# A change to a kernel

A Trainium2 kernel in raw Bass. Each change is traced through the code before it is run; then its result is given, and at the end why.

## The kernel

This version passes the check below. Parts that the changes do not touch are left out, as marked.

~~~python
import concourse.bass as bass
from concourse import mybir
from contextlib import ExitStack
def gnn_then_selected_lstm(
    nc: bass.Bass,
    x: bass.AP,
    src_main: bass.AP,
    src_tail: bass.AP,
    dst_main: bass.AP,
    dst_tail: bass.AP,
    ew_main: bass.AP,
    ew_tail: bass.AP,
    scalars: bass.AP,
    w_ih: bass.AP,
    w_hh: bass.AP,
    b_ih: bass.AP,
    b_hh: bass.AP,
    w_sel_state: bass.AP,
    w_sel_x: bass.AP,
    out: bass.AP,
):
    f32, f16, i32, u32 = mybir.dt.float32, mybir.dt.float16, mybir.dt.int32, mybir.dt.uint32
    ALU, ACT, AX = mybir.AluOpType, mybir.ActivationFunctionType, mybir.AxisListType
    P = 128
    N, D = x.shape
    RT = -(-N // P)
    NP = RT * P
    LAST = N - (RT - 1) * P
    KC = D // P
    S = w_sel_x.shape[2]
    G = 4
    SUB = D // P
    EC = src_main.shape[1]
    ET = src_tail.shape[0]
    NQ = 4
    ECP = -(-(EC + 1) // NQ) * NQ
    NN = NP * NP
# ... lines 38 to 48 stand in the diff
    GATE_SCALE = float(2 ** (A + B + 1))
    PIECES = ((0, 2 * P, 0), (2 * P, P, 3 * P), (3 * P, P, 2 * P))
# ... lines 51 to 58 stand in the diff
    with ctx:
        def sb(name, shape, dt, where=ctx):
            return where.enter_context(nc.sbuf_tensor(name, shape, dt))
        def sem(name):
            return ctx.enter_context(nc.semaphore(name))
        ident = sb("ident", [P, P], f32)
        ones = sb("ones", [P, P], f32)
        xT = sb("xT", [P, KC, NP], f32)
# ... lines 67 to 76 left out
        biases = sb("biases", [P, S * G * SUB], f32)
        bias2 = sb("bias2", [P, S * G * SUB], f32)
        gscale = sb("gscale", [P, S * G * SUB], f32)
        wselx = sb("wselx", [P, KC, S], f32)
        wsel = sb("wsel", [P, S, 2 * SUB], f32)
        lx_t = sb("lx_t", [P, RT, S], f32)
# ... lines 83 to 85 left out
        with ExitStack() as graph:
            X = sb("X", [P, RT, D], f32, graph)
            O0 = sb("O0", [P, RT, D], f32, graph)
            O1 = sb("O1", [P, RT, D], f32, graph)
            Adj = sb("Adj", [P, RT, NP], f32, graph)
            Adj1 = sb("Adj1", [P, CW], f32, graph)
            sim = sb("sim", [P, 2, NP], f32, graph)
# ... lines 93 to 114 left out
        M_parts = Adj1[:, 0:RT * NP].bitcast(f16).rearrange("p (a t n) -> p a t n", a=2, t=RT)
        O_parts = [o[:, :, :].bitcast(f16).rearrange("p t (a d) -> p a t d", a=2) for o in (O0, O1)]
        adj_words = Adj[:, :, :].rearrange("p t n -> p (t n)")
        XB = adj_words[:, 0:RT * D].rearrange("p (t d) -> p t d", t=RT)
# ... lines 119 to 128 stand in the diff
        otan = sb("otan", [P, SUB], f32)
        gates = sb("gates", [P, 3 * SUB], f32)
        acts = sb("acts", [P, 4 * SUB], f32)
        cprod = sb("cprod", [P, 2 * SUB], f32)
        osig = sb("osig", [P, SUB], f32)
        tanc = sb("tanc", [P, SUB], f32)
        hfull = sb("hfull", [P, SUB], f32)
        hparts = sb("hparts", [P, SUB, 2], f16)
        lx_now = sb("lx_now", [P, S], f32)
        owsel = sb("owsel", [P, SUB, S], f32)
        wselT = sb("wselT", [P, 2 * SUB, S], f32)
        lmax = sb("lmax", [1, 1], f32)
# ... lines 141 to 153 stand in the diff
        logit_ps = ps[0:1, 1, 0:S]
        unit_ps = ps[:, 3, 0:TB]
        x_in = sem("x_in")
        square_ready = sem("square_ready")
# ... lines 158 to 197 left out
        x1_ready = sem("x1_ready")
        x1_out = sem("x1_out")
        y_ready = sem("y_ready")
        lx_mm = sem("lx_mm")
# ... lines 202 to 220 stand in the diff
        lx_set = sem("lx_set")
        logits_mm = sem("logits_mm")
        lmax_ready = sem("lmax_ready")
# ... lines 224 to 230 stand in the diff
        ogate_mm = sem("ogate_mm")
        oturned = sem("oturned")
        osum_ready = sem("osum_ready")
        otan_ready = sem("otan_ready")
        turned = sem("turned")
        gx_set = sem("gx_set")
        gates_ready = sem("gates_ready")
        acts_ready = sem("acts_ready")
        cprod_ready = sem("cprod_ready")
        osig_ready = sem("osig_ready")
        c_ready = sem("c_ready")
        tanc_ready = sem("tanc_ready")
        h_full = sem("h_full")
        h_high = sem("h_high")
# ... lines 245 to 251 left out
        NTQ = KC * len(TQ)
        block = ctx.enter_context(nc.Block())
        @block.sync
        def _(sp):
            sp.wait_ge(zero_set, 1)
            sp.dma_start(X[:, 0:RT - 1, :], x[0:(RT - 1) * P, :].rearrange("(t p) d -> p t d", p=P)).then_inc(x_in, 16)
            sp.dma_start(X[0:LAST, RT - 1, :], x[(RT - 1) * P:N, :]).then_inc(x_in, 16)
# ... lines 259 to 262 left out
                sp.wait_ge(scattered[b], 16 * EIT * (NQ // 2))
            sp.dma_start(Adj[:, :, :], adj[0][0:NN].rearrange("(t p n) -> p t n", p=P, n=NP)).then_inc(adj_in, 16)
            sp.dma_start(Adj1[:, 0:RT * NP].rearrange("p (t n) -> p t n", t=RT),
                         adj[1][0:NN].rearrange("(t p n) -> p t n", p=P, n=NP)).then_inc(adj_in, 16)
# ... lines 267 to 330 stand in the diff
                    sp.wait_ge(out_sum, SUB * (t - 1))
                sp.dma_start(x1_t[:, b, :], x1_dram[t * P:(t + 1) * P, :]).then_inc(x1_back[b], 16)
            for b in range(2):
                sp.wait_ge(out_done[b], 16 * (RT // 2))
        @block.gpsimd
        def _(pool):
# ... lines 337 to 342 left out
            pool.affine_select(out=ident[:, :], in_=ident[:, :], compare_op=ALU.not_equal, fill=1.0, base=0,
                               pattern=[[-1, P]], channel_multiplier=1).then_inc(masks, 1)
            pool.iota(dump_i[:, :], pattern=[[0, 1]], base=NN, channel_multiplier=1).then_inc(masks, 1)
            last_word = pool.alloc_register("last_word")
            pool.reg_mov(last_word, P * CW - 1)
            pool.wait_ge(adj_zeroed, 32)
            for q in range(NQ):
                pool.sem_inc(places_free[q], 1)
            def scatter(q, n):
                pool.wait_ge(places_ready[q], n)
                pool.wait_ge(edge_out[q], n)
                pool.sem_inc(scatter_seen, 1)
                pool.indirect_dma_start(
                    out=adj[q % 2].rearrange("(n a) -> n a", a=1),
                    out_offset=bass.IndirectOffsetOnAxis(ap=where_[:, q, :], axis=0),
                    in_=total[:, q, :], in_offset=None, compute_op=ALU.add,
                    bounds_check=last_word, oob_is_err=True).then_inc(scattered[q % 2], 16)
            def landed(q, n16):
                pool.wait_ge(scattered[q % 2], n16)
                pool.sem_inc(places_free[q], 1)
            scatter(0, 1)
            scatter(1, 1)
            landed(0, 16)
            scatter(2, 1)
            landed(1, 16)
            scatter(3, 1)
            landed(2, 32)
            with pool.Fori(1, EIT) as i:
# ... lines 371 to 375 left out
                landed(3, before)
                scatter(1, n)
                landed(0, first)
                scatter(2, n)
                landed(1, first)
                scatter(3, n)
                landed(2, second)
            landed(3, 32 * EIT)
# ... lines 384 to 391 left out
            with pool.Fori(0, ITERS // 2) as i:
# ... lines 393 to 395 left out
            for b in range(WB):
                pool.sem_inc(whh_low[b], 1)
            with pool.Fori(0, WIT) as i:
                n = pool.snap(i + 1)
                for b in range(WB):
                    j = 2 * (b % 2)
                    chunk = bass.ds(i * (WB // 2) + b // 2, 1)
                    pool.wait_ge(whh_high[b], n)
                    for first, size, to in PIECES:
                        part = pool.tensor_tensor(WH[:, chunk, 1, j:j + 2, to:to + size].rearrange("p a j n -> p (a j) n"),
                                                  wst[:, b, :, first:first + size],
# ... lines 407 to 422 stand in the diff
            def link(ins):
                chain[0] += 1
                ins.then_inc(a, 1)
                act.wait_ge(a, chain[0])
            act.dma_start(scal[:, :], scalars).then_inc(small_in, 16)
            act.dma_start(biases[:, :], b_ih).then_inc(small_in, 16)
# ... lines 429 to 437 left out
            act.activation(ab[:, 2:3], scal_b[:, 2:3], ACT.Exp, scale=-2.0).then_inc(ab_ready, 1)
# ... lines 439 to 443 left out
            def evacuate_transposes(first):
                for k in range(KC):
                    for q, (r0, m) in enumerate(TQ):
                        i = first + k * len(TQ) + q
                        act.wait_ge(trans_mm, i + 1)
                        act.activation(xT[:, k, r0 * P:(r0 + m) * P], ps[:, i % 8, 0:m * P], ACT.Copy).then_inc(trans_out, 1)
            evacuate_transposes(0)
            act.wait_ge(ab_ready, 3)
            for r in range(RT):
                for c, (c0, m) in enumerate(COLS):
# ... lines 454 to 458 left out
                    act.activation(sim[:, r % 2, c0:c0 + m], ps[:, 2 + 3 * (r % 2) + c, 0:m], ACT.Exp,
                                   scale=ab[:, 3:4]).then_inc(sim_exp, 1)
            for r in range(RT):
                act.wait_ge(m_ready, r + 1)
                act.activation(M_parts[:, 0, r, :], Adj[:, r, :], ACT.Copy).then_inc(m_high, 1)
            def high_part(new, r, n):
                act.wait_ge(t_ready, n)
                act.activation(new[:, 0, r, :], T[:, r, :], ACT.Copy).then_inc(t_high, 1)
            for r in range(RT):
                high_part(O_parts[1], r, r + 1)
            with act.Fori(0, ITERS // 2) as i:
# ... lines 470 to 476 left out
            w_v = w_hh.rearrange("p (c b n) -> p c b n", c=S * KC, b=2)
            def load_half(i, b):
                act.wait_ge(whh_low[b], act.snap(i + 1))
                act.dma_start(wst[:, b, :, :].rearrange("p j n -> p (j n)"),
                              w_v[:, bass.ds(i * (WB // 2) + b // 2, 1), b % 2, :].rearrange("p a n -> p (a n)")).then_inc(whh_in[b], 16)
            def split_halves(i, more):
                for b in range(WB):
                    j = 2 * (b % 2)
                    if b + 2 < WB:
                        load_half(i, b + 2)
                    elif more:
                        load_half(act.snap(i + 1), b + 2 - WB)
                    act.wait_ge(whh_in[b], act.snap(i * 16 + 16))
                    chunk = bass.ds(i * (WB // 2) + b // 2, 1)
                    act.activation(wst[:, b, :, 0:3 * P], wst[:, b, :, 0:3 * P], ACT.Copy, scale=float(2 ** (A - 1))).then_inc(whh_scaled[b], 1)
                    act.activation(wst[:, b, :, 3 * P:D], wst[:, b, :, 3 * P:D], ACT.Copy, scale=float(2 ** A)).then_inc(whh_scaled[b], 1)
                    act.wait_ge(whh_scaled[b], act.snap(i * 2 + 2))
                    for first, size, to in PIECES:
                        part = act.activation(WH[:, chunk, 0, j:j + 2, to:to + size].rearrange("p a j n -> p (a j) n"),
                                              wst[:, b, :, first:first + size], ACT.Copy)
                    part.then_inc(whh_high[b], 1)
            for b in range(2):
                load_half(act.snap(0), b)
            with act.Fori(0, WIT - 1) as i:
# ... lines 501 to 538 stand in the diff
                act.wait_ge(out_sum, SUB * (t + 1))
                act.dma_start(out[t * P:t * P + rows, :], out_t[0:rows, b, :]).then_inc(out_done[b], 16)
        @block.vector
        def _(dve):
            chain = [0]
            def link(ins):
                chain[0] += 1
                ins.then_inc(v, 1)
                dve.wait_ge(v, chain[0])
# ... lines 548 to 550 left out
            dve.memset(ident[:, :], 0.0).then_inc(consts, 1)
# ... lines 552 to 554 left out
            for s in range(S):
                link(dve.memset(ramp[:, s:s + 1], float(S - s)))
            dve.wait_ge(scal_mm, 1)
            dve.tensor_copy(scal_b[:, :], ps[:, 7, 0:3 + S]).then_inc(scal_mm, 1)
# ... lines 559 to 561 left out
            def inverse_root(to):
                roots[0] += 1
                dve.sem_inc(square_ready, 1)
# ... lines 565 to 568 left out
                link(dve.tensor_scalar(newton[:, :], newton[:, :], -0.5, 1.5, ALU.mult, ALU.add))
# ... lines 570 to 603 left out
            with dve.Fori(0, EIT) as i:
# ... lines 605 to 607 left out
                for b in range(NQ):
                    dve.tensor_scalar(kdiag[:, b, :], ident[:, :], kcol[b], None, ALU.mult).then_inc(kd_ready[b], 1)
                for b in range(NQ):
                    dve.wait_ge(kr_ready[b], n)
                    dve.tensor_scalar(same[:, b, :], ps[:, 2 * b, 0:P], kcol[b], None, ALU.is_equal).then_inc(same_ready[b], 1)
# ... lines 613 to 618 left out
                for b in range(NQ):
                    dve.wait_ge(shift_ready[b], n)
                    dve.wait_ge(places_free[b], n)
                    dve.tensor_tensor(where_[:, b, :], shift[:, b:b + 1], kcol[b], ALU.add).then_inc(places_ready[b], 1)
                    dve.wait_ge(total_mm[b], n)
                    dve.tensor_copy(total[:, b, :], ps[:, 2 * b + 1, 0:1]).then_inc(edge_out[b], 1)
            dve.wait_ge(adj_in, 32)
            for r in range(RT):
                dve.tensor_tensor(Adj[:, r, :], Adj[:, r, :], Adj1[:, r * NP:(r + 1) * NP], ALU.add).then_inc(adj_sum, 1)
# ... lines 628 to 647 left out
            for r in range(RT):
                link(dve.tensor_tensor(Adj[:, r, :], Adj[:, r, :], inv_b, ALU.mult))
                blk = Adj[:, r, r * P:(r + 1) * P]
                dve.scalar_tensor_tensor(out=blk, in0=ident[:, :], scalar=adn[:, r:r + 1], in1=blk,
                                         op0=ALU.mult, op1=ALU.add).then_inc(m_ready, 1)
            dve.wait_ge(m_low, RT)
            for r in range(RT):
                dve.tensor_scalar(T[:, r, :], O0[:, r, :], float(2 ** OS), None, ALU.mult).then_inc(t_ready, 1)
            for r in range(RT):
                link(dve.tensor_scalar(XB[:, r, :], O0[:, r, :], bdn[:, r:r + 1], None, ALU.mult))
            dve.sem_inc(prop_ready, 1)
            with dve.Fori(0, ITERS // 2) as i:
                for half in range(2):
                    for r in range(RT):
                        dve.wait_ge(prop_mm, dve.snap(i * (2 * RT) + (half * RT + r + 1)))
                        dve.scalar_tensor_tensor(out=T[:, r, :], in0=ps[:, r % 8, :], scalar=float(2.0 ** -MS), in1=XB[:, r, :],
                                                 op0=ALU.mult, op1=ALU.add).then_inc(t_ready, 1)
            dve.wait_ge(t_ready, (ITERS + 1) * RT)
            for r in range(RT):
                link(dve.scalar_tensor_tensor(out=X[:, r, :], in0=T[:, r, :], scalar=float(2.0 ** -OS), in1=X[:, r, :],
                                              op0=ALU.mult, op1=ALU.add))
            dve.sem_inc(x1_ready, 1)
# ... lines 670 to 675 left out
            bsel = scal_b[:, 3:3 + S].rearrange("p (a s) -> p a s", a=1).broadcast_to([P, RT, S])
            link(dve.tensor_tensor(lx_t[:, :, :], ps[:, 0, 0:RT * S].rearrange("p (t s) -> p t s", s=S), bsel, ALU.add))
            link(dve.memset(lx_t[0:1, 0, :], 0.0))
            link(dve.memset(lx_t[0:1, 0, 0:1], 1.0))
            link(dve.tensor_reduce(lx_m[:, :], lx_t[:, :, :], AX.X, ALU.max))
            link(dve.tensor_tensor(lx_w[:, :, :], lx_t[:, :, :], lx_m[:, :].rearrange("p (t a) -> p t a", a=1).broadcast_to([P, RT, S]), ALU.is_ge))
            link(dve.tensor_tensor(lx_w[:, :, :], lx_w[:, :, :], ramp[:, :].rearrange("p (a s) -> p a s", a=1).broadcast_to([P, RT, S]), ALU.mult))
            dve.tensor_reduce(pick_t[:, :], lx_w[:, :, :], AX.X, ALU.max).then_inc(lx_ready, 1)
            link(dve.tensor_tensor(biases[:, :], biases[:, :], bias2[:, :], ALU.add))
            bv = biases[:, :].rearrange("p (s g c) -> p s g c", s=S, g=G)
            link(dve.tensor_scalar(bv[:, :, 0:3, :], bv[:, :, 0:3, :], GATE_SCALE / 2, None, ALU.mult))
            link(dve.tensor_scalar(bv[:, :, 3:4, :], bv[:, :, 3:4, :], GATE_SCALE, None, ALU.mult))
# ... lines 688 to 711 stand in the diff
            link(dve.memset(lx_now[:, :], 0.0))
            dve.sem_inc(lx_ready, 1)
            link(dve.memset(tanc[:, :], 0.0))
            link(dve.memset(owsel[:, :, :], 0.0))
# ... lines 716 to 722 stand in the diff
                dve.wait_ge(logits_mm, n)
                dve.tensor_reduce(lmax[:, :], logit_ps, AX.X, ALU.max).then_inc(lmax_ready, 1)
                dve.wait_ge(lmax_ready, n)
                dve.scalar_tensor_tensor(out=lmark[:, :], in0=logit_ps, scalar=lmax[:, 0:1], in1=ramp[0:1, :],
                                         op0=ALU.is_ge, op1=ALU.mult).then_inc(lmark_ready, 1)
                dve.wait_ge(lmark_ready, n)
                dve.tensor_reduce(pick[:, :], lmark[:, :], AX.X, ALU.max).then_inc(pick_ready, 1)
            def cell(m):
                dve.wait_ge(guess_mm, m)
                dve.wait_ge(settled, m)
                dve.tensor_reduce(hsum[:, :], gate_ps.rearrange("p (c q) -> p c q", q=32), AX.X, ALU.add,
                                  apply_transpose=True).then_inc(turned, 1)
                dve.wait_ge(turned, m)
                dve.wait_ge(gx_set, m)
                dve.tensor_tensor(gates[:, :], hsum[:, :], gx_now[:, 0:3 * SUB], ALU.add).then_inc(gates_ready, 1)
                dve.wait_ge(ogate_mm, m)
                dve.tensor_reduce(osum[:, 0, :], ogate_ps.rearrange("p (c q) -> p c q", q=32), AX.X, ALU.add,
                                  apply_transpose=True).then_inc(oturned, 1)
                dve.wait_ge(oturned, m)
                dve.tensor_tensor(osum[:, 1, :], osum[:, 0, :], gx_now[:, 3 * SUB:4 * SUB], ALU.add).then_inc(osum_ready, 1)
                dve.wait_ge(acts_ready, m)
                dve.scalar_tensor_tensor(out=cprod[:, :], in0=acts[:, 0:2 * SUB], scalar=1.0, in1=acts[:, 2 * SUB:4 * SUB],
                                         op0=ALU.add, op1=ALU.mult).then_inc(cprod_ready, 1)
                dve.wait_ge(cprod_ready, m)
# ... lines 747 to 756 stand in the diff
                dve.tensor_tensor(hparts[:, :, 0], osig[:, :], tanc[:, :], ALU.mult).then_inc(h_high, 1)
# ... lines 758 to 779 stand in the diff
                b = t % 2
                rows = P if t < RT - 1 else LAST
                if t >= 2:
# ... lines 783 to 785 left out
                x1_v = x1_t[0:rows, b, :].rearrange("p (j s q) -> p s j q", j=4, s=SUB)
                out_v = out_t[0:rows, b, :].rearrange("p (j s q) -> p s j q", j=4, s=SUB)
                for s in range(SUB):
                    dve.scalar_tensor_tensor(out=out_v[:, s, :, :],
                                             in0=ps[0:rows, 2 + b, s * P:(s + 1) * P].rearrange("p (j q) -> p j q", j=4),
                                             scalar=float(2.0 ** -(B + 1)), in1=x1_v[:, s, :, :],
                                             op0=ALU.mult, op1=ALU.add).then_inc(out_sum, 1)
        @block.tensor
        def _(pe):
            pe.wait_ge(consts, 1)
            pe.wait_ge(small_in, 16 * 5)
            nc.tensor.matmul(ps[:, 7, 0:3 + S], ones[0:1, :], scal[0:1, :], start=True, stop=True).then_inc(scal_mm, 1)
            pe.wait_ge(masks, 4)
            pe.wait_ge(scal_mm, 2)
            def transposes(src, first, ready, want):
                for k in range(KC):
                    for q, (r0, m) in enumerate(TQ):
# ... lines 803 to 805 left out
                        for r in range(r0, r0 + m):
                            if k == 0:
                                pe.wait_ge(ready, r + 1)
                            last = nc.tensor.transpose(ps[:, i % 8, (r - r0) * P:(r - r0 + 1) * P],
                                                       src[:, r, k * P:(k + 1) * P], ident[:, :])
                        last.then_inc(trans_mm, 1)
            transposes(O1, 0, xn_ready, 0)
            pe.wait_ge(trans_out, NTQ)
            with pe.Fori(0, EIT) as i:
                n = pe.snap(i + 1)
                for b in range(NQ):
                    pe.wait_ge(kd_ready[b], n)
                    nc.tensor.matmul(ps[:, 2 * b, 0:P], ones[:, :], kdiag[:, b, :], start=True, stop=True).then_inc(kr_ready[b], 1)
                for b in range(NQ):
                    pe.wait_ge(same_ready[b], n)
                    nc.tensor.matmul(ps[:, 2 * b + 1, 0:1], same[:, b, :], ew[:, bass.ds(i * NQ + b, 1)],
# ... lines 822 to 824 left out
            for r in range(RT):
                for c, (c0, m) in enumerate(COLS):
                    if r >= 2:
                        pe.wait_ge(sim_exp, NCH * (r - 2) + c + 1)
                    for k in range(KC):
                        last = nc.tensor.matmul(ps[:, 2 + 3 * (r % 2) + c, 0:m], xT[:, k, r * P:(r + 1) * P],
                                                xT[:, k, c0:c0 + m], start=(k == 0), stop=(k == KC - 1))
                    last.then_inc(sim_mm, 1)
            pe.wait_ge(adj_ready, RT)
            for c, (c0, m) in enumerate(COLS):
                for r in range(RT):
                    last = nc.tensor.matmul(ps[:, c, 0:m], ones[:, :], Adj[:, r, c0:c0 + m], start=(r == 0), stop=(r == RT - 1))
            last.then_inc(deg_mm, 1)
            pe.wait_ge(prop_ready, 1)
            with pe.Fori(0, ITERS // 2) as i:
                for half in range(2):
                    old = O_parts[1 - half]
                    for r in range(RT):
                        pe.wait_ge(t_ready, pe.snap(i * (2 * RT) + (half * RT + r + RT - (1 if r < RT - 8 else 7))))
                        for c in range(RT):
                            if r == 0:
                                pe.wait_ge(t_low, pe.snap(i * (2 * RT) + (half * RT + c + 1)))
                            for m_part, o_part in ((0, 0), (0, 1), (1, 0)):
                                last = nc.tensor.matmul(ps[:, r % 8, :], M_parts[:, m_part, c, r * P:(r + 1) * P], old[:, o_part, c, :],
                                                        start=(c == 0 and m_part + o_part == 0), stop=(c == RT - 1 and m_part == 1))
                        last.then_inc(prop_mm, 1)
            transposes(O1, NTQ, y_ready, 0)
            pe.wait_ge(trans_out, 2 * NTQ)
            pe.sem_inc(graph_free, 1)
            for t in range(RT):
                for k in range(KC):
                    last = nc.tensor.matmul(ps[:, 0, t * S:(t + 1) * S], xT[:, k, t * P:(t + 1) * P], wselx[:, k, :],
# ... lines 857 to 882 stand in the diff
            def cell_products(s, done):
                for k in range(KC):
                    for part in range(2):
                        for j in range(4):
                            last = nc.tensor.matmul(gate_ps[32 * j:32 * j + 2, :], hparts[:, k, :], WH[:, s * KC + k, part, j, 0:3 * P],
                                                    start=(k == 0 and part == 0), stop=(k == KC - 1 and part == 1),
                                                    tile_position=(0, 32 * j))
                last.then_inc(done, 1)
            def output_products(s):
                for k in range(KC):
                    for part in range(2):
                        for j in range(4):
                            last = nc.tensor.matmul(ogate_ps[32 * j:32 * j + 2, :], hparts[:, k, :], WH[:, s * KC + k, part, j, 3 * P:4 * P],
                                                    start=(k == 0 and part == 0), stop=(k == KC - 1 and part == 1),
                                                    tile_position=(0, 32 * j))
                last.then_inc(ogate_mm, 1)
            def of_set(value, work):
                with pe.If_lt(value, 3):
                    with pe.If_lt(value, 2):
                        work(3)
                    with pe.Else():
                        work(2)
                with pe.Else():
                    with pe.If_lt(value, 4):
                        work(1)
                    with pe.Else():
                        work(0)
# ... lines 910 to 917 stand in the diff
                pe.reg_mov(guess, guess_next)
                def guessed(s):
                    logits(n)
                    pe.wait_ge(h_ready, n)
                    cell_products(s, guess_mm)
                    pe.reg_load(guess_next, pick_row[0:1, bass.ds(t + 1, 1)])
                    pe.wait_ge(pick_ready, n)
                    pe.sem_inc(pick_seen, 1)
                    pe.reg_load(chosen, pick[0:1, 0:1])
                    with pe.If_eq(chosen, S - s):
                        pe.sem_inc(settled, 1)
                        output_products(s)
                def repeated(s):
                    cell_products(s, settled)
                    output_products(s)
# ... lines 933 to 963 stand in the diff
                rows = P if t < RT - 1 else LAST
                if t >= 2:
                    pe.wait_ge(out_sum, SUB * (t - 1))
                for s in range(SUB):
                    last = nc.tensor.transpose(ps[0:rows, 2 + t % 2, s * P:(s + 1) * P], hist[:, s, t * P:t * P + rows], ident[:, :])
                last.then_inc(out_mm, 1)
def kernel(**inputs):
# ... lines 971 to 975 left out
    P, D, S = 128, get["x"].shape[1], get["L0_ffn_W_ih"].shape[0]
    edges = get["src"].shape[0]
    main = edges // P * P
    order = [0, 1, 3, 2]
    def cut(a):
        return a[:main].reshape(P, main // P), a[main:].reshape(edges - main, 1)
    def by_unit(a):
        a = a.reshape(S, 4, 4, 4, 32)[::-1, order]
        return a.transpose(2, 4, 0, 1, 3).reshape(P, S * 16)
    whh = get["L0_ffn_W_hh"].reshape(S, 4, 4, P, 4, 4, 32)[:, order]
    whh = whh.transpose(4, 6, 0, 5, 2, 1, 3).reshape(P, S * 4 * 4 * D)
    wih = get["L0_ffn_W_ih"].reshape(S, 4, 4, 4, 32, 4, P)[::-1, order]
    wih = wih.transpose(6, 0, 1, 5, 3, 2, 4).reshape(P, S, 4, 4 * D)
    wsel = get["L0_ffn_W_sel"]
    wsel_h = wsel[:, 0:D].reshape(S, 4, 4, 32).transpose(1, 3, 0, 2).reshape(P, S, 4)
    wsel_c = wsel[:, D:2 * D].reshape(S, 4, 4, 32).transpose(1, 3, 0, 2).reshape(P, S, 4)
# ... lines 992 to 994 left out
    arrays = {
# ... lines 996 to 1000 left out
        "w_ih": wih, "w_hh": whh,
# ... lines 1002 to 1015 left out
~~~

## The check

Each version is built for the chip and then run in the instruction-level simulator with its race detector on. The run must end, and the outputs must be finite and agree with the reference within bounds. A version can fail by a data race, a semaphore race, a deadlock, NaN or inf, wrong values, a read of memory that it has not written, or a refusal by the build. The simulator fills memory that was never written with NaN and refuses most reads of bytes that still belong to an earlier tile. The race detector takes semaphore waits and drains, with what follows from them, as order. Queue order serves between TensorE's matmuls and transposes, except in the row-tile case below; on another engine it does not order a compute instruction's write after an earlier compute instruction's read, whatever the distance. It also counts as data races, when nothing orders them, two engines on one PSUM bank and 32-partition quadrant, reads included; two matmuls from different row tiles of one tiling mode into one bank and quadrant; and two Pool instructions in which different Q7 cores both read or both write the same 16 partitions, the cores being counted from each operand's start partition. A wait on an engine's compute instruction covers its earlier compute instructions. Most reads of SBUF or PSUM bytes last written under another tensor's name are refused, padding included.

## Change 1, to the kernel above

~~~diff
--- before.py
+++ after.py
@@ -38,11 +38,11 @@
     CW = NN // P + 1
     ITERS = 10
     COLS = [(c, min(512, NP - c)) for c in range(0, NP, 512)]
-    TB = 250
+    TB = 64
+    BLOCKS = -(-N // TB)
+    UNITS = S * 4 * 4
     SG = S * G
-    CHUNKS = (N // TB - 1) * SG
-    TG = 25
-    NBLK = N // TG
+    AHEAD = (BLOCKS - 1) * TB
     EPS = 1e-5
     A, B = 11, 13
     MS, OS = 15, 11
@@ -51,8 +51,6 @@
     WB = 4
     WIT = S * KC * 2 // WB
     adj = [nc.dram_tensor(f"adjacency_{b}", (P * CW,), f32, kind="Internal").ap() for b in range(2)]
-    gx_dram = nc.dram_tensor("gate_inputs", (SG, P, N, SUB), f32, kind="Internal").ap()
-    lx_dram = nc.dram_tensor("logit_inputs", (NP, S), f32, kind="Internal").ap()
     pick_dram = nc.dram_tensor("guessed_sets", (NP,), i32, kind="Internal").ap()
     x1_dram = nc.dram_tensor("x1_rows", (NP, D), f32, kind="Internal").ap()
     ctx = ExitStack()
@@ -119,10 +117,12 @@
         T = adj_words[:, RT * D:2 * RT * D].rearrange("p (t d) -> p t d", t=RT)
         inv_b = sim[:, 0, :]
         WH = sb("WH", [P, S * KC, 2, 4, D], f16)
-        with ExitStack() as project:
-            wst = sb("wst", [P, WB, 2, D], f32, project)
-            wih = sb("wih", [P, G, KC, D], f32, project)
-            gstage = sb("gstage", [P, 2, TB, SUB], f32, project)
+        gxb = sb("gxb", [P, 2 * TB, UNITS], f32)
+        wst = gxb[:, TB:2 * TB, :].rearrange("p t c -> p (t c)").rearrange("p (b j n) -> p b j n", b=WB, j=2)
+        wring = sb("wring", [P, SUB, KC, P], f32)
+        wcur = sb("wcur", [P, KC, P], f32)
+        xcur = sb("xcur", [P, KC, TB], f32)
+        ubias = sb("ubias", [P, UNITS], f32)
         gx_now = sb("gx_now", [P, G * SUB], f32)
         hsum = sb("hsum", [P, 3 * SUB], f32)
         osum = sb("osum", [P, 2, SUB], f32)
@@ -141,13 +141,9 @@
         lmark = sb("lmark", [1, S], f32)
         pick = sb("pick", [1, 1], i32)
         hist = xT
-        gblk = sb("gblk", [P, 2, SG, TG, SUB], f32)
-        wih_next = sb("wih_next", [P, SUB, KC, P], f32)
-        gx_next = sb("gx_next", [P, 2, TB, SUB], f32)
-        lx_row = sb("lx_row", [1, NP, S], f32)
         pick_row = sb("pick_row", [1, NP], i32)
-        x1_t = wih_next[:, 0:2, :, :].rearrange("p b k n -> p b (k n)")
-        out_t = wih_next[:, 2:4, :, :].rearrange("p b k n -> p b (k n)")
+        x1_t = wring[:, 0:2, :, :].rearrange("p b k n -> p b (k n)")
+        out_t = wring[:, 2:4, :, :].rearrange("p b k n -> p b (k n)")
         ps = ctx.enter_context(nc.psum_tensor("ps", [P, 8, 512], f32))
         gate_ps = ps[:, 0, 0:3 * P]
         ogate_ps = ps[:, 4, 0:P]
@@ -202,19 +198,18 @@
         lx_ready = sem("lx_ready")
         lx_out = sem("lx_out")
         graph_free = sem("graph_free")
-        wih_in = [sem(f"wih_in{g}") for g in range(G)]
         proj_mm = sem("proj_mm")
         proj_out = sem("proj_out")
-        gx_stored = sem("gx_stored")
         whh_in = [sem(f"whh_in{b}") for b in range(WB)]
         whh_scaled = [sem(f"whh_scaled{b}") for b in range(WB)]
         whh_high = [sem(f"whh_high{b}") for b in range(WB)]
         whh_low = [sem(f"whh_low{b}") for b in range(WB)]
-        wih_next_in = sem("wih_next_in")
+        wring_in = [sem(f"wring_in{u}") for u in range(SUB)]
+        wring_free = sem("wring_free")
+        wcur_set = sem("wcur_set")
         unit_mm = sem("unit_mm")
         unit_out = sem("unit_out")
         rows_in = sem("rows_in")
-        gblk_in = [sem(f"gblk_in{b}") for b in range(2)]
         hist_free = sem("hist_free")
         h_ready = sem("h_ready")
         owsel_ready = sem("owsel_ready")
@@ -224,7 +219,7 @@
         lmark_ready = sem("lmark_ready")
         pick_ready = sem("pick_ready")
         scatter_seen = sem("scatter_seen")
-        stage_seen = sem("stage_seen")
+        pieces_seen = sem("pieces_seen")
         pick_seen = sem("pick_seen")
         guess_mm = sem("guess_mm")
         settled = sem("settled")
@@ -267,64 +262,26 @@
             sp.wait_ge(x1_ready, 1)
             sp.dma_start(x1_dram.rearrange("(t p) d -> p t d", p=P), X[:, :, :]).then_inc(x1_out, 16)
             sp.wait_ge(lx_ready, 1)
-            sp.dma_start(lx_dram.rearrange("(t p) s -> p t s", p=P), lx_t[:, :, :]).then_inc(lx_out, 16)
             sp.dma_start(pick_dram.rearrange("(t p) -> p t", p=P), pick_t[:, :], allow_slow_non_contiguous=True).then_inc(lx_out, 16)
             sp.wait_ge(x1_out, 16)
             sp.wait_ge(graph_free, 1)
-            for g in range(G):
-                sp.dma_start(wih[:, g, :, :].rearrange("p k n -> p (k n)"), w_ih[:, 0, g, :]).then_inc(wih_in[g], 16)
-            row = [0, 1, 3, 2]
-            def store(s, g):
-                taken = sp.snap(s * (G * SUB) + (g * SUB + SUB + 8))
-                landed = sp.snap(s * (16 * G) + (16 * g + 32))
-                chunk = sp.snap(s * G + row[g])
-                sp.wait_ge(proj_out, taken)
-                sp.sem_inc(stage_seen, 1)
-                sp.wait_ge(gx_stored, landed)
-                sp.dma_start(gx_dram[bass.ds(chunk, 1), :, 0:TB, :].rearrange("a p t c -> p (a t c)"),
-                             gstage[:, g % 2, :, :].rearrange("p t c -> p (t c)")).then_inc(gx_stored, 16)
-            with sp.Fori(0, S - 1) as s:
+            w_units = w_ih.rearrange("p s g (k u n) -> p s g k u n", k=KC, u=SUB)
+            order = [0, 1, 3, 2]
+            def load_units(q):
                 for g in range(G):
-                    sp.wait_ge(proj_mm, sp.snap(s * (G * SUB) + (g + 1) * SUB))
-                    sp.dma_start(wih[:, g, :, :].rearrange("p k n -> p (k n)"),
-                                 w_ih[:, bass.ds(s + 1, 1), g, :].rearrange("p a n -> p (a n)")).then_inc(wih_in[g], 16)
-                    store(s, g)
-            for g in range(G):
-                store(sp.snap(S - 1), g)
-            sp.wait_ge(gx_stored, 16 * (SG + 2))
-            sp.wait_ge(lx_out, 32)
-            for b in range(WB):
-                sp.wait_ge(whh_low[b], WIT + 1)
-            sp.dma_start(lx_row[0:1, :, :], lx_dram.rearrange("(a t) s -> a t s", a=1)).then_inc(rows_in, 16)
+                    for u in range(SUB):
+                        sp.wait_ge(wring_free, sp.snap(q * (G * SUB) + (g * SUB + u + 1)))
+                        sp.dma_start(wring[:, u, :, :], w_units[:, bass.ds(q % S, 1), order[g], :, u, :].rearrange("p a k n -> p (a k) n")
+                                     ).then_inc(wring_in[u], 16)
+            with sp.Fori(0, S) as q:
+                load_units(q)
+            sp.wait_ge(lx_out, 16)
             sp.dma_start(pick_row[0:1, :], pick_dram.rearrange("(a t) -> a t", a=1)).then_inc(rows_in, 16)
-            for b in range(2):
-                sp.dma_start(gblk[:, b, :, :, :].rearrange("p s t c -> p s (t c)"),
-                             gx_dram[:, :, b * TG:(b + 1) * TG, :].rearrange("s p t c -> p s (t c)")).then_inc(gblk_in[b], 16)
-            w_units = w_ih.rearrange("p s g (k u n) -> p (s g) k u n", k=KC, u=SUB)
-            def load_unit(c, u):
-                sp.dma_start(wih_next[:, bass.ds(u, 1), :, :].rearrange("p a k n -> p (a k) n"),
-                             w_units[:, bass.ds(c % SG, 1), :, bass.ds(u, 1), :].rearrange("p a k u n -> p (a k) (u n)")
-                             ).then_inc(wih_next_in, 16)
-            def store_chunk(c, c4, g):
-                sp.wait_ge(unit_out, sp.snap(c * SUB + (SUB + 1)))
-                sp.wait_ge(gx_stored, sp.snap(c * 16 + 16 * (SG + 2)))
-                sp.dma_start(gx_dram[bass.ds((c4 % S) * G + row[g], 1), :, bass.ds((c // SG) * TB + TB, TB), :].rearrange("a p t c -> p (a t c)"),
-                             gx_next[:, bass.ds(c % 2, 1), :, :].rearrange("p a t c -> p (a t c)")).then_inc(gx_stored, 16)
+            with sp.Fori(S, BLOCKS * S) as q:
+                load_units(q)
+            sp.wait_ge(wring_free, BLOCKS * UNITS + SUB)
             for u in range(SUB):
-                load_unit(sp.snap(0), u)
-                sp.wait_ge(wih_next_in, 16 * (u + 1))
-            with sp.Fori(0, CHUNKS // G) as c4:
-                for g in range(G):
-                    c = sp.snap(c4 * G + g)
-                    with sp.Fori(0, SUB) as u:
-                        t = sp.snap(c * SUB + u)
-                        sp.wait_ge(unit_mm, sp.snap(t + 1))
-                        sp.wait_ge(wih_next_in, sp.snap(t * 16 + 16 * SUB))
-                        load_unit(sp.snap(c + 1), u)
-                    store_chunk(c, c4, g)
-            sp.wait_ge(unit_mm, CHUNKS * SUB)
-            sp.wait_ge(wih_next_in, 16 * (CHUNKS + 1) * SUB)
-            sp.wait_ge(gx_stored, 16 * (SG + 2 + CHUNKS))
+                sp.wait_ge(wring_in[u], 16 * BLOCKS * SG)
             for t in range(RT):
                 b = t % 2
                 if t >= 2:
@@ -407,16 +364,36 @@
                                                   WH[:, chunk, 0, j:j + 2, to:to + size].rearrange("p a j n -> p (a j) n"),
                                                   ALU.subtract)
                     part.then_inc(whh_low[b], 1)
-            pool.wait_ge(rows_in, 32)
+            pool.wait_ge(rows_in, 16)
             pool.wait_ge(lx_ready, 2)
-            pool.tensor_copy(lx_now[0:1, :], lx_row[0:1, 0, :]).then_inc(lx_set, 1)
-            def side_steps(t, n):
-                pool.wait_ge(logits_mm, n)
-                pool.tensor_copy(lx_now[0:1, :], lx_row[0:1, bass.ds(t + 1, 1), :].rearrange("a t s -> a (t s)")).then_inc(lx_set, 1)
+            def logits_of(t):
+                pool.tensor_tensor(lx_now[:, :], lx_t[:, bass.ds(t // P, 1), :].rearrange("p t s -> p (t s)"),
+                                   ident[:, bass.ds(t % P, 1)].broadcast_to([P, S]), ALU.mult).then_inc(lx_set, 1)
+            logits_of(pool.snap(0))
+            def keep_state(t, n):
                 pool.wait_ge(h_full, n)
                 pool.tensor_copy(hist[:, :, bass.ds(t, 1)].rearrange("p s t -> p (s t)"), hfull[:, :]).then_inc(hist_free, 1)
-            with pool.Fori(0, N) as t:
-                side_steps(t, pool.snap(t + 1))
+            def next_logits(t, n):
+                pool.wait_ge(logits_mm, n)
+                logits_of(pool.snap(t + 1))
+            with pool.Fori(0, BLOCKS - 1) as b:
+                pool.wait_ge(unit_out, pool.snap(b * TB + 1))
+                pool.tensor_copy(xcur[:, :, :], xT[:, :, bass.ds(b * TB + TB, TB)])
+                with pool.Fori(0, TB // SUB) as i:
+                    for u in range(SUB):
+                        t = pool.snap(b * TB + i * SUB + u)
+                        n = pool.snap(t + 1)
+                        pool.wait_ge(wring_in[u], pool.snap(b * (16 * SG) + i * 16 + (16 * SG + 16)))
+                        pool.wait_ge(unit_out, n)
+                        pool.tensor_copy(wcur[:, :, :], wring[:, u, :, :]).then_inc(wcur_set, 1)
+                        pool.wait_ge(wcur_set, n)
+                        pool.sem_inc(wring_free, 1)
+                        next_logits(t, n)
+                        keep_state(t, n)
+            with pool.Fori(AHEAD, N) as t:
+                n = pool.snap(t + 1)
+                next_logits(t, n)
+                keep_state(t, n)
         @block.scalar
         def _(act):
             chain = [0]
@@ -501,38 +478,28 @@
                 split_halves(i, True)
             split_halves(act.snap(WIT - 1), False)
             act.activation(root[:, :], square[:, :], ACT.Tanh)
-            def act_block(i, b, stored):
-                act.wait_ge(gblk_in[b], act.snap(i * 16 + 16))
-                with act.Fori(0, TG) as tl:
-                    n = act.snap(i * (2 * TG) + tl + (b * TG + 1))
-                    act.wait_ge(pick_ready, n)
-                    act.sem_inc(pick_seen, 1)
-                    r = act.value_load(pick[0:1, 0:1], min_val=1, max_val=S)
-                    act.activation(gx_now[:, :].rearrange("p (g c) -> p g c", g=G),
-                                   gblk[:, b, bass.ds(r * G - G, G), bass.ds(tl, 1), :].rearrange("p s t c -> p s (t c)"),
-                                   ACT.Copy).then_inc(gx_set, 1)
-                    act.wait_ge(gates_ready, n)
-                    act.activation(acts[:, 0:3 * SUB], gates[:, :], ACT.Tanh, scale=1.0 / GATE_SCALE).then_inc(acts_ready, 1)
-                    act.wait_ge(osum_ready, n)
-                    act.activation(otan[:, :], osum[:, 1, :], ACT.Tanh, scale=1.0 / GATE_SCALE).then_inc(otan_ready, 1)
-                    act.wait_ge(c_ready, n)
-                    act.activation(tanc[:, :], acts[:, 3 * SUB:4 * SUB], ACT.Tanh, scale=0.5).then_inc(tanc_ready, 1)
-                if stored is not None:
-                    act.wait_ge(gx_set, act.snap(i * (2 * TG) + ((b + 1) * TG + 1)))
-                    act.wait_ge(gx_stored, stored)
-                    act.dma_start(gblk[:, b, :, :, :].rearrange("p s t c -> p s (t c)"),
-                                  gx_dram[:, :, bass.ds(i * (2 * TG) + (b + 2) * TG, TG), :].rearrange("s p t c -> p s (t c)")
-                                  ).then_inc(gblk_in[b], 16)
-            ahead = -(-CHUNKS * SUB // (2 * TG)) - 1
-            with act.Fori(0, ahead) as i:
-                stored = act.snap(i * (16 * SG // (TB // (2 * TG) - 1)) + 16 * (SG + 2))
-                for b in range(2):
-                    act_block(i, b, stored)
-            with act.Fori(ahead, NBLK // 2 - 1) as i:
-                for b in range(2):
-                    act_block(i, b, 16 * (SG + 2 + CHUNKS))
-            for b in range(2):
-                act_block(act.snap(NBLK // 2 - 1), b, None)
+            def gates_of(t):
+                n = act.snap(t + 1)
+                act.wait_ge(pick_ready, n)
+                act.sem_inc(pick_seen, 1)
+                r = act.value_load(pick[0:1, 0:1], min_val=1, max_val=S)
+                act.activation(gx_now[:, :], gxb[:, bass.ds(t % (2 * TB), 1), bass.ds(r * (G * SUB) - G * SUB, G * SUB)].rearrange("p t c -> p (t c)"),
+                               ACT.Copy).then_inc(gx_set, 1)
+                act.wait_ge(gates_ready, n)
+                act.activation(acts[:, 0:3 * SUB], gates[:, :], ACT.Tanh, scale=1.0 / GATE_SCALE).then_inc(acts_ready, 1)
+                act.wait_ge(osum_ready, n)
+                act.activation(otan[:, :], osum[:, 1, :], ACT.Tanh, scale=1.0 / GATE_SCALE).then_inc(otan_ready, 1)
+                act.wait_ge(c_ready, act.snap(n + 1))
+                act.activation(tanc[:, :], acts[:, 3 * SUB:4 * SUB], ACT.Tanh, scale=0.5).then_inc(tanc_ready, 1)
+                return n
+            with act.Fori(0, BLOCKS - 1) as b:
+                with act.Fori(0, TB) as i:
+                    n = gates_of(act.snap(b * TB + i))
+                    act.wait_ge(unit_mm, n)
+                    act.activation(gxb[:, bass.ds(((b + 1) % 2) * TB, TB), bass.ds(i, 1)].rearrange("p t c -> p (t c)"), unit_ps, ACT.Identity,
+                                   scale=gscale[:, bass.ds(i, 1)], bias=ubias[:, bass.ds(i, 1)]).then_inc(unit_out, 1)
+            with act.Fori(AHEAD, N) as t:
+                gates_of(t)
             for t in range(RT):
                 b = t % 2
                 rows = P if t < RT - 1 else LAST
@@ -688,24 +655,26 @@
             link(dve.tensor_scalar(wsel[:, :, 0:SUB], wsel[:, :, 0:SUB], 0.5, None, ALU.mult))
             link(dve.tensor_scalar(wsel[:, :, SUB:2 * SUB], wsel[:, :, SUB:2 * SUB], 0.5, None, ALU.mult))
             gv = gscale[:, :].rearrange("p (s g c) -> p s g c", s=S, g=G)
-            link(dve.memset(gv[:, :, 0:3, :], GATE_SCALE / 2))
-            link(dve.memset(gv[:, :, 3:4, :], GATE_SCALE))
+            link(dve.memset(gv[:, :, :, :], GATE_SCALE / 2))
+            link(dve.memset(gv[:, :, 2:3, :], GATE_SCALE))
             dve.wait_ge(graph_free, 1)
             dve.wait_ge(x1_out, 16)
-            dve.sem_inc(proj_out, 8)
-            dve.sem_inc(gx_stored, 32)
-            with dve.Fori(0, S) as s:
-                for c in range(G * SUB):
-                    if c % SUB == 0:
-                        dve.wait_ge(gx_stored, dve.snap(s * (16 * G) + 16 * (c // SUB + 1)))
-                    dve.wait_ge(proj_mm, dve.snap(s * (G * SUB) + (c + 1)))
-                    dve.tensor_scalar(gstage[:, c // SUB % 2, :, c % SUB], ps[:, c % 8, 0:TB], GATE_SCALE if c // SUB == 3 else GATE_SCALE / 2,
-                                      biases[:, bass.ds(s * (G * SUB) + c, 1)], ALU.mult, ALU.add).then_inc(proj_out, 1)
+            uv = ubias[:, :].rearrange("p (s g c) -> p s g c", s=S, g=G)
+            link(dve.tensor_copy(uv[:, :, 0:2, :], bv[:, :, 0:2, :]))
+            link(dve.tensor_copy(uv[:, :, 2:3, :], bv[:, :, 3:4, :]))
+            link(dve.tensor_copy(uv[:, :, 3:4, :], bv[:, :, 2:3, :]))
+            dve.sem_inc(proj_out, SUB)
+            dve.sem_inc(wring_free, SUB)
+            with dve.Fori(0, SG) as q:
+                for u in range(SUB):
+                    unit = dve.snap(q * SUB + u)
+                    dve.wait_ge(proj_mm, dve.snap(q * SUB + (u + 1)))
+                    dve.tensor_scalar(gxb[:, 0:TB, bass.ds(unit, 1)].rearrange("p t c -> p (t c)"), ps[:, 4 + u, 0:TB],
+                                      gscale[:, bass.ds(unit, 1)], ubias[:, bass.ds(unit, 1)], ALU.mult, ALU.add).then_inc(proj_out, 1)
             for b in range(WB):
                 dve.wait_ge(whh_low[b], WIT + 1)
-            dve.wait_ge(gx_stored, 16 * (SG + 2))
-            dve.wait_ge(proj_mm, S * G * SUB)
-            dve.wait_ge(proj_out, S * G * SUB + 8)
+            dve.wait_ge(proj_mm, UNITS)
+            dve.wait_ge(proj_out, UNITS + SUB)
             link(dve.memset(gate_ps, 0.0))
             link(dve.memset(ogate_ps, 0.0))
             link(dve.memset(acts[:, 3 * SUB:4 * SUB], 0.0))
@@ -716,7 +685,7 @@
             link(dve.tensor_copy(wselT[:, :, :], wsel[:, :, :].rearrange("p s c -> p c s")))
             dve.memset(hparts[:, :, :], 0.0).then_inc(h_ready, 1)
             for one in (guess_mm, settled, ogate_mm, turned, gx_set, oturned, acts_ready, cprod_ready, otan_ready, osig_ready,
-                        tanc_ready, h_high, owsel_ready):
+                        tanc_ready, h_high, owsel_ready, c_ready, unit_out):
                 dve.sem_inc(one, 1)
             dve.sem_inc(hist_free, 2)
             def choose(n):
@@ -747,10 +716,10 @@
                 dve.scalar_tensor_tensor(out=acts[:, 3 * SUB:4 * SUB], in0=cprod[:, SUB:2 * SUB], scalar=0.5, in1=cprod[:, 0:SUB],
                                          op0=ALU.mult, op1=ALU.add).then_inc(c_ready, 1)
                 dve.wait_ge(otan_ready, m)
+                dve.tensor_scalar(osig[:, :], otan[:, :], 1.0, float(2 ** B), ALU.add, ALU.mult).then_inc(osig_ready, 1)
+                dve.wait_ge(hist_free, m)
                 dve.scalar_tensor_tensor(out=owsel[:, :, :], in0=otan[:, :].rearrange("p (c a) -> p c a", a=1).broadcast_to([P, SUB, S]),
                                          scalar=1.0, in1=wselT[:, SUB:2 * SUB, :], op0=ALU.add, op1=ALU.mult).then_inc(owsel_ready, 1)
-                dve.wait_ge(hist_free, m)
-                dve.tensor_scalar(osig[:, :], otan[:, :], 1.0, float(2 ** B), ALU.add, ALU.mult).then_inc(osig_ready, 1)
                 dve.wait_ge(tanc_ready, m)
                 dve.wait_ge(osig_ready, m)
                 dve.tensor_tensor(hfull[:, :], osig[:, :], tanc[:, :], ALU.mult).then_inc(h_full, 1)
@@ -758,22 +727,11 @@
                 dve.wait_ge(h_high, m)
                 dve.tensor_tensor(hparts[:, :, 1], hfull[:, :], hparts[:, :, 0], ALU.subtract).then_inc(h_ready, 1)
             choose(1)
-            dve.sem_inc(unit_out, 1)
             def step(t):
                 m = dve.snap(t + 2)
                 cell(m)
                 choose(m)
-            with dve.Fori(0, CHUNKS) as c:
-                with dve.Fori(0, SUB) as u:
-                    t = dve.snap(c * SUB + u)
-                    step(t)
-                    column = dve.snap((c % SG) * SUB + u)
-                    dve.wait_ge(gx_stored, dve.snap(c * 16 + 16 * (SG + 1)))
-                    dve.wait_ge(unit_mm, dve.snap(t + 1))
-                    dve.tensor_scalar(gx_next[:, bass.ds(c % 2, 1), :, bass.ds(u, 1)].rearrange("p a t c -> p (a t c)"), unit_ps,
-                                      gscale[:, bass.ds(column, 1)], biases[:, bass.ds(column, 1)],
-                                      ALU.mult, ALU.add).then_inc(unit_out, 1)
-            with dve.Fori(CHUNKS * SUB, N - 1) as t:
+            with dve.Fori(0, N - 1) as t:
                 step(t)
             cell(N + 1)
             for t in range(RT):
@@ -857,26 +815,26 @@
                                             start=(k == 0), stop=(k == KC - 1))
             last.then_inc(lx_mm, 1)
             pe.wait_ge(lx_ready, 1)
-            with pe.Fori(0, S) as s:
-                n16 = pe.snap(s * 16 + 16)
-                for g in range(G):
-                    pe.wait_ge(wih_in[g], n16)
-                    for u in range(SUB):
-                        c = g * SUB + u
-                        pe.wait_ge(proj_out, pe.snap(s * (G * SUB) + (c + 1)))
-                        for k in range(KC):
-                            last = nc.tensor.matmul(ps[:, c % 8, 0:TB], wih[:, g, k, u * P:(u + 1) * P],
-                                                    xT[:, k, 0:TB], start=(k == 0), stop=(k == KC - 1))
-                        last.then_inc(proj_mm, 1)
+            with pe.Fori(0, SG) as q:
+                for u in range(SUB):
+                    pe.wait_ge(wring_in[u], pe.snap(q * 16 + 16))
+                    pe.sem_inc(pieces_seen, 1)
+                    pe.wait_ge(proj_out, pe.snap(q * SUB + (u + 1)))
+                    for k in range(KC):
+                        last = nc.tensor.matmul(ps[:, 4 + u, 0:TB], wring[:, u, k, :], xT[:, k, 0:TB], start=(k == 0), stop=(k == KC - 1))
+                    last.then_inc(proj_mm, 1)
+                    pe.wait_ge(proj_mm, pe.snap(q * SUB + (u + 1)))
+                    pe.sem_inc(wring_free, 1)
             for b in range(WB):
                 pe.wait_ge(whh_low[b], WIT + 1)
             def logits(n):
                 pe.wait_ge(lx_set, n)
                 nc.tensor.matmul(logit_ps, ones[:, 0:1], lx_now[:, :], start=True, stop=False)
-                pe.wait_ge(owsel_ready, n)
+                pe.wait_ge(c_ready, n)
                 for k in range(SUB):
                     nc.tensor.matmul(logit_ps, acts[:, 3 * SUB + k:3 * SUB + k + 1], wselT[:, k, :], start=False, stop=False)
                 pe.wait_ge(tanc_ready, n)
+                pe.wait_ge(owsel_ready, n)
                 for k in range(SUB):
                     last = nc.tensor.matmul(logit_ps, tanc[:, k:k + 1], owsel[:, k, :], start=False, stop=(k == SUB - 1))
                 last.then_inc(logits_mm, 1)
@@ -910,8 +868,7 @@
             guess = pe.alloc_register("guess")
             guess_next = pe.alloc_register("guess_next")
             chosen = pe.alloc_register("chosen")
-            column = pe.alloc_register("column")
-            pe.wait_ge(rows_in, 32)
+            pe.wait_ge(rows_in, 16)
             pe.sem_inc(pick_seen, 1)
             pe.reg_load(guess_next, pick_row[0:1, 0:1])
             def step(t, n):
@@ -933,31 +890,14 @@
                 of_set(guess, guessed)
                 with pe.If_ne(chosen, guess):
                     of_set(chosen, repeated)
-            def unit(c, u, n, w_in):
-                pe.wait_ge(wih_next_in, w_in)
-                pe.wait_ge(unit_out, n)
+            with pe.Fori(0, AHEAD) as t:
+                n = pe.snap(t + 1)
+                step(t, n)
+                pe.wait_ge(wcur_set, n)
                 for k in range(KC):
-                    last = nc.tensor.matmul(unit_ps, wih_next[:, u, k, :], xT[:, k, bass.ds((c // SG) * TB + TB, TB)],
-                                            start=(k == 0), stop=(k == KC - 1))
+                    last = nc.tensor.matmul(unit_ps, wcur[:, k, :], xcur[:, k, :], start=(k == 0), stop=(k == KC - 1))
                 last.then_inc(unit_mm, 1)
-            with pe.Fori(0, CHUNKS) as c:
-                with pe.Fori(0, SUB) as u:
-                    t = pe.snap(c * SUB + u)
-                    n = pe.snap(t + 1)
-                    step(t, n)
-                    w_in = pe.snap(t * 16 + 16)
-                    pe.reg_mov(column, u)
-                    with pe.If_lt(column, 2):
-                        with pe.If_lt(column, 1):
-                            unit(c, 0, n, w_in)
-                        with pe.Else():
-                            unit(c, 1, n, w_in)
-                    with pe.Else():
-                        with pe.If_lt(column, 3):
-                            unit(c, 2, n, w_in)
-                        with pe.Else():
-                            unit(c, 3, n, w_in)
-            with pe.Fori(CHUNKS * SUB, N) as t:
+            with pe.Fori(AHEAD, N) as t:
                 step(t, pe.snap(t + 1))
             pe.wait_ge(hist_free, N + 2)
             for t in range(RT):
~~~

### Trace

1. Hunks in order. Sizes follow the old `TB = 250`, `N//TB` and the pieces: N about 1000, RT 8, D 512, S 4, KC 4, SUB 4.
 - Constants: TB 64, BLOCKS 16, UNITS 64, AHEAD 960. `gx_dram` and `lx_dram` go.
 - SBUF: `gxb` [128,128,64] with `wst` as its upper half, and `wring`, `wcur`, `xcur`, `ubias`. `wih`, `gstage`, `gblk`, `gx_next`, `lx_row` go; `x1_t`/`out_t` move to `wring`.
 - Semaphores: `wring_in[u]`, `wring_free`, `wcur_set`.
 - sync: streams weight pieces through `wring`.
 - Pool: logits from `lx_t`, weight copies, state copies.
 - Act: `gates_of` reads `gxb`; a unit evacuation writes it.
 - Vector: gate order, `ubias`, first projection, seeds for `c_ready` and `unit_out`, `hist_free` wait moved.
 - Tensor: projection through `wring`, banks 4..7; unit matmul in bank 3.

2. Space. `gxb` is 32 KiB, `wring` 8, `wcur` 2, `xcur` 1, `ubias` 0.25. The removed `project` scope held 16 + 32 + about 8 KiB, and later buffers go too. The total shrinks. `wst` needs 4·2·512 = 4096 words, and 64·64 = 4096 fits exactly.

3. Is the gate order right? `order = [0, 1, 3, 2]` puts source index 3 in column group 2; `uv[:, :, 2:3, :]` copies `bv[:, :, 3:4, :]`, and `gv[:, :, 2:3, :]` gets the full GATE_SCALE. The old `row` table placed groups identically. Values agree.

4. Logits. `lx_t[:, t // P, :]` times column `t % P` of `ident` keeps row t alone, and the matmul with `ones[:, 0:1]` sums partitions. The last call is t = 1000: tile 7, row 104, inside `lx_t`. Overwriting `lx_now` waits `logits_mm`. Both operands start at partition 0, so each Pool core stays on its own partitions.

5. State order. The `c_ready` seed makes cell(2) give 2; PE's `wait_ge(c_ready, n)` matches, and Act waits `n + 1`. At t = 0 the waits of logits(1) on `c_ready`, `tanc_ready` and `owsel_ready` need only seeds, so they close no cycle. `osig` is now written before the `hist_free` wait; its previous readers precede the vector engine's own `wait_ge(h_high, m)` or are the instruction it names. Closed.

6. `xcur` and `wcur`. Pool waits `unit_out` n before overwriting `wcur`; at n = 2 that is the seed plus one evacuation, which followed unit matmul 1. `xcur` is refilled at `b * TB + 1`, after the last matmul of the block before. Copies for b = 14 take columns 960..1023, within 1024, and state writes reach column 960 later. `wcur_set` covers the earlier `xcur` copy.

7. `wring` counts. Load number n (from 0) waits `wring_free >= n + 1`. Increments: vector 4 at once, PE 64, Pool 960: 1028, which equals `BLOCKS * UNITS + SUB`. Each `wring_in[u]` ends at 16·256 = 4096, as waited. No deadlock in the totals.

8. Three engines increment `wring_free`; are those increments ordered? Vector to PE: PE's first follows `wring_in[0] >= 16`, which follows a load gated on the vector's 4. Ordered. PE to Pool: Pool's first `pool.sem_inc(wring_free, 1)` follows `wring_in[0] >= 272` (load 64, gated on 65 = 4 + 61), `unit_out >= 1` and its own `wcur_set`. The `unit_out` seed follows `dve.wait_ge(proj_mm, UNITS)`.

9. What does `proj_mm` = 64 prove? Unit 63's matmuls are issued after PE's 63rd increment, so 63 PE increments are ordered before Pool's first. The 64th follows PE's own `wait_ge(proj_mm, 64)`, and nothing on the vector or Pool side waits for it. `rows_in` comes from sync after load 63, whose wait is 64 = 4 + 60; `lx_ready` 2 comes from the vector after the same `proj_mm`. `logits_mm` is waited only after Pool's increment.

10. Who waits there? Load 67 (slot 3) waits `wring_free >= 68`. At 67 = 4 + 63, either PE's 64th or Pool's first can bring 68. Load 64 can already have landed, so Pool is not held behind that wait either. Two unordered increments from different engines can meet one wait. The bytes are safe either way, since matmul 63 is complete by `proj_mm`, but the semaphore order is ambiguous on the printed lines.

11. `gxb` in Act. At t = 63 Act writes column 63 of rows 64..127 (`unit_out` to 65). At t = 64 it reads row 64 after `pick_ready` 65. Is the write waited on? `pick_ready` 65 needs logits(65): `lx_set` 65 (Pool, t = 63, before its wait for `unit_out` 65), `c_ready`, `tanc_ready` and `owsel_ready` 65. `tanc_ready` 65 is Act's instruction just before that evacuation, so it covers column 62 but not 63. Nothing else waits on `unit_out` 65 before the read.

12. So when r = 4 (columns 48..63) at t = 64, 128, ..., 960, Act reads an element its own preceding evacuation wrote, with no semaphore between. The Trainium skill's PSUM page calls Act's queue strict FIFO, but its VectorE page measures an unwaited same-engine read after write as stale. The kernel's own `whh_scaled` wait guards the same pattern. This is a data race, depending on the pick at a block boundary.

13. Remaining places. Writing the `wst` half at b = 0 follows `whh_low` through the vector. Bank 3 is reused by the unit matmuls only after `unit_out` through `wcur_set`. `x1_t` loads wait for all frees and loads. The omitted Act lines before `load_half` are not judged.

14. Weighing. The handover of `wring_free` from PE to Pool is met first, before t = 0 finishes, and depends on no data; the `gxb` race comes at t = 64 at the earliest and needs set r = 4. The forecast is a semaphore race on `wring_free`, with the data race on `gxb` as the next likely report.

Verdict before the run: it fails with a semaphore race (chance of passing: 17 in 100).

### Result

The version failed with a semaphore race.

~~~text
SemaphoreRace: Pool (I-799) increments semaphore 199:wring_free from 68 to 69 and is not ordered after SP (I-4944)'s wait for it >= 68, which can be met by PE (I-3513) (incremented it to 68) and also by this update: on hardware the wait may pass after either.
~~~

## Trying a fix

Steps 8 to 10 found it. SP (I-4944) is load 67, PE (I-3513) is the 64th increment (to 68), and Pool (I-799) is Pool's first. Pool needs a wait for UNITS + SUB = 68 before it increments. The `gxb` race of steps 11 and 12 is mended too, with a wait on `unit_out`.

~~~diff
--- before.py
+++ after.py
@@ -367,4 +367,5 @@
             pool.wait_ge(rows_in, 16)
             pool.wait_ge(lx_ready, 2)
+            pool.wait_ge(wring_free, UNITS + SUB)
             def logits_of(t):
                 pool.tensor_tensor(lx_now[:, :], lx_t[:, bass.ds(t // P, 1), :].rearrange("p t s -> p (t s)"),
@@ -499,4 +500,5 @@
                     act.activation(gxb[:, bass.ds(((b + 1) % 2) * TB, TB), bass.ds(i, 1)].rearrange("p t c -> p (t c)"), unit_ps, ACT.Identity,
                                    scale=gscale[:, bass.ds(i, 1)], bias=ubias[:, bass.ds(i, 1)]).then_inc(unit_out, 1)
+                    act.wait_ge(unit_out, act.snap(n + 1))
             with act.Fori(AHEAD, N) as t:
                 gates_of(t)
~~~

Before Pool increments, 68 can only be the vector's 4 plus PE's 64, so Pool's first increment follows everything that load 67 counts. PE reaches that total from loads 0 to 63 alone, so no cycle appears. After its evacuation at n, Act's `unit_out` count is n + 1 with the seed, so the new Act wait ends and orders the block-boundary read. No bytes are added. The main risk is a fault behind left-out lines. Chance of passing: 77 in 100.

The patched version passed the check.

The run confirms that the build accepts both waits and that the check passes; the patched version was not run on a chip. The Pool wait orders the handover of `wring_free`, where Pool before waited only for `proj_mm` 64 through the vector. The Act wait stands in each pass, though one after each block would do. No run tested either hunk alone.

## Why change 1 failed

The rule for a wait for at least a count decides: an increment that the wait did not count is safe if it is ordered after the wait, or after the increments that the wait counted. Pool's first was ordered after neither. Before the change the weight loads met no such handover: the loads into `wih` waited on `proj_mm`, and those into `wih_next` on `unit_mm`, both raised by PE alone.

On a chip this wait does no harm by the code: load 67 refills slot 3, whose last reader, matmul 63, is complete by `proj_mm` 64 on either path (not run). Only the checker objects.

The trace in hindsight. The forecast was right, and steps 8 to 10 hold. The sizes in steps 1 and 4 (N about 1000, last call t = 1000), and the counts built on them in steps 6, 7 and 12, rest on a guess, since N is not printed; step 13 left unseen Act lines unjudged.

The second fault named, Act reading the `gxb` element of its own preceding evacuation, was not reported, so no run shows it. By the code it stands in the failing version when the pick value is 4 (columns 48..63) at a block boundary. The patched version closes it with `act.wait_ge(unit_out, act.snap(n + 1))`, which is 65 at t = 63.

To carry over. When a counting semaphore passes from one incrementing engine to another, check for each wait near the handover that an increment by the new engine which the wait does not count is ordered after that wait, or after the increments that the wait counts. To be ordered after the work that those increments report is not enough where, as here, each is a separate `sem_inc` issued after that work.
